# A change to a kernel

A Trainium2 kernel in raw Bass. Each change is traced through the code before it is run; then its result is given, and at the end why.

## The inputs

From the reference program:

~~~python
kernel_name = 'mk_adaln_d1_jaxref_r8_3c0ce7'
~~~

The reference program's inputs, by name, type and shape:

~~~text
L0_attn_hidden_states: float32 [1, 2048, 256]
L0_attn_in_proj_w: float32 [1024, 256]
L0_attn_conv_w: float32 [512, 1, 4]
L0_attn_conv_b: float32 [512]
L0_attn_x_proj_w: float32 [160, 512]
L0_attn_dt_proj_w: float32 [512, 128]
L0_attn_dt_proj_b: float32 [512]
L0_attn_A_log: float32 [512, 16]
L0_attn_D: float32 [512]
L0_attn_out_proj_w: float32 [256, 512]
L0_ffn_gate_w: float32 [64, 256]
L0_ffn_gu_w: float32 [64, 128, 256]
L0_ffn_dp_w: float32 [64, 256, 64]
L0_ffn_sh_gate_w: float32 [64, 256]
L0_ffn_sh_up_w: float32 [64, 256]
L0_ffn_sh_down_w: float32 [256, 64]
L0_ffn_sh_gate1_w: float32 [1, 256]
L0_c: float32 [1, 256]
L0_wmod: float32 [256, 1536]
~~~

## The kernel

This version passes the check below. Parts that the changes do not touch are left out, as marked.

~~~python
from contextlib import ExitStack
import concourse.bass as bass
from concourse import mybir
P = 128
def adaln_mamba_moe(nc, x_in, in_proj, conv_w, conv_b, x_proj, dt_proj, dt_b, a_log, d_skip,
                    out_proj, router, pair_w, cond, wmod, out):
    fp32 = mybir.dt.float32
    bf16 = mybir.dt.bfloat16
    i32 = mybir.dt.int32
    ALU = mybir.AluOpType
    ACT = mybir.ActivationFunctionType
    AX = mybir.AxisListType
    L, H = x_in.shape
    KH = H // P
    DB = conv_b.shape[1]
    TAPS = conv_w.shape[2]
    N = a_log.shape[2]
    R = dt_proj.shape[0]
    E = router.shape[2] - 1
    PAIRS = pair_w.shape[0]
    T = 512
    CH = L // T
    TT = T // P
    EPS = 1e-5
    BODIES = 8
    SLOTS = 4
    HALVES = 2
# ... lines 28 to 37 left out
    ROUND = PIECES + DB
    FREE = 1
    ctx = ExitStack()
    with ctx:
        def sb(name, shape, dt=fp32):
            return ctx.enter_context(nc.sbuf_tensor(name, shape, dt))
        def sem(name):
            return ctx.enter_context(nc.semaphore(name))
# ... lines 46 to 48 left out
        w_xp = sb("w_xp", [P, DB, R + 2 * N])
        w_dt = sb("w_dt", [R, DB * P])
        b_dt = sb("b_dt", [P, DB])
        a_neg = sb("a_neg", [P, DB, N])
        d_sk = sb("d_sk", [P, DB])
        w_out = sb("w_out", [P, DB, H])
        w_rt = sb("w_rt", [P, KH, E + 1])
        ident = sb("ident", [P, P])
        zeros_bf = sb("zeros_bf", [P, T], bf16)
        c_col = sb("c_col", [P, KH])
        c_th = sb("c_th", [P, KH])
# ... lines 60 to 68 stand in the diff
        x_mid = [sb(f"x_mid{i}", [P, TT, H]) for i in range(2)]
        stats = sb("stats", [P, 2 * TT, 6])
        mean_var = sb("mean_var", [P, 2 * TT, 2])
# ... lines 72 to 78 left out
        z_gate = sb("z_gate", [P, DB, T])
        dt = [sb(f"dt{i}", [P, DB, T]) for i in range(2)]
        dtu = sb("dtu", [P, DB, T])
        y = sb("y", [P, DB, T])
        dt_low = sb("dt_low", [R, T])
# ... lines 84 to 90 stand in the diff
        states = sb("states", [P, HALVES, DB, T])
        prod = sb("prod", [P, 2, 2, T])
        carry = sb("carry", [P, DB, N])
        w_gu = sb("w_gu", [P, SLOTS, GU])
        w_down = sb("w_down", [P, SLOTS, H])
        w_rep = sb("w_rep", [P, SLOTS, T])
        d_diag = w_rep[:, :, 0:P]
# ... lines 98 to 102 left out
        o_fm = tmp_b[:, 0:KH, :]
# ... lines 104 to 112 left out
        bank = [ctx.enter_context(nc.psum_tensor(f"bank{i}", [P, T], fp32)) for i in range(8)]
        gate_ps, up_ps, out_ps = bank[0:2], bank[2], bank[4:6]
        b_ps = bank[3]
        b_ps_first = bank[5]
        def b_in_psum(p, i):
            return p == 0 or not (isinstance(i, int) and i == 0)
        def b_bank(p):
            return b_ps_first if p == 0 else b_ps
# ... lines 121 to 126 stand in the diff
            if in_seam(p, i, c, e):
                return bank[5] if p == 1 else bank[3]
            if p == 0:
                return bank[6 + e]
            return bank[1] if i == 0 and e == 0 else bank[6]
# ... lines 132 to 135 left out
        def piece_bank(index):
            if index < PIECES:
                b = (index - KH) % DB if index < KH + DB else index - KH - DB - 1
                return bank[(6, 7, 2, 3)[b]] if KH <= index < KH + DB or KH + DB < index < PIECES - 1 \
                    else bank[5 if index in (1, PIECES - 1) else 4]
            if index < ROUND + PIECES:
                return bank[4]
            return bank[4] if index % ROUND >= PIECES and index % 2 else bank[7]
# ... lines 144 to 148 left out
        logits_ps, w_ps = bank[3], bank[5]
        after_logits = logits_ps[:, 0:TT * (E + 1)].rearrange("p (t e) -> p t e", e=E + 1)
        e_val, sh_th = after_logits[:, :, 0:E], after_logits[:, :, E:E + 1]
# ... lines 152 to 157 stand in the diff
        dve_setup = sem("dve_setup")
        dve_setup_steps = sem("dve_setup_steps")
        silu_c_th = sem("silu_c_th")
        silu_c_rep = sem("silu_c_rep")
        mod_ready = sem("mod_ready")
        setup_done = sem("setup_done")
# ... lines 164 to 169 stand in the diff
        dve_post = sem("dve_post")
        xn_ready = sem("xn_ready")
        xn2_ready = sem("xn2_ready")
        xn2T_ready = sem("xn2T_ready")
        piece_ready = sem("piece_ready")
        piece_read = sem("piece_read")
# ... lines 176 to 182 left out
        u_th_ready = sem("u_th_ready")
        u_ready = sem("u_ready")
        y_started = sem("y_started")
        bc_written = sem("bc_written")
        dt_ready = sem("dt_ready")
        dtu_first = sem("dtu_first")
        dtu_ready = sem("dtu_ready")
        b_arrived = [sem(f"b_arrived{i}") for i in range(HALVES)]
        c_arrived = [sem(f"c_arrived{i}") for i in range(HALVES)]
        b_ps_ready = sem("b_ps_ready")
# ... lines 193 to 227 left out
            eng.wait_ge(signal, value)
            eng.sem_inc(waits_passed, 1)
        SA, CA, GA, SB, CB, GB = range(6)
        def col(j, k):
# ... lines 232 to 238 stand in the diff
            return slice(0, SH) if is_shared(j) else slice(0, P)
        def at_quarters(eng, p, quarter, piece):
            for k in range(QUARTERS):
                quarter(k // SLOTS, k % SLOTS)
                piece(k)
        @block.sync
# ... lines 245 to 264 stand in the diff
                    .then_inc(x_arrived, 16)
            def write_bc(c):
                sp.wait_ge(piece_read, KH + 2 if c == 0 else reads(c * ROUND + PIECES))
                sp.dma_start(bc_dram[c % 2], bc_low[:]).then_inc(bc_written, 16)
            def load_b(p, i, hf):
                before, body = (p - 1, BODIES - 1) if isinstance(i, int) and i == 0 else (p, i - 1)
                if before > 0 and b_in_psum(before, body):
                    wait_alone(sp, b_ps_ready, b_copies(before, body, hf))
                else:
                    wait_alone(sp, dbu_done[hf], (i + p * BODIES) * 2 + FREE)
                sp.dma_start(b_rep[:, hf, :], bc_dram[p % 2][bass.ds(i * HALVES + hf, 1), :].to_broadcast([P, T])) \
                    .then_inc(b_arrived[hf], 16)
            def load_c(p, i, hf):
                wait_alone(sp, prod_done[hf], (i + p * BODIES) * SLOTS + FREE)
                sp.dma_start(c_repl[:, hf, :],
                             bc_dram[p % 2][bass.ds(i * HALVES + hf + N, 1), :].to_broadcast([P, T])) \
                    .then_inc(c_arrived[hf], 16)
            def load_gate_up(m, j, s):
                if not isinstance(j, int) or j >= SLOTS:
                    sp.wait_ge(up_ready, j - SLOTS + m * PAIRS + 1)
                elif m > 0:
                    sp.wait_ge(up_ready, m * PAIRS - (SLOTS - j) % SLOTS)
                else:
                    sp.wait_ge(conv_ready, 2 * DB)
                sp.dma_start(w_gu[:, s, :], pair_w[bass.ds(j, 1), :, 0:GU].rearrange("a p n -> (a p) n")) \
                    .then_inc(gu_arrived[s], 16)
            def load_down(m, j, s, before):
                wait_alone(sp, pair_done[s], m * LOADS[s] + before + FREE)
                sp.dma_start(w_down[:, s, :], pair_w[bass.ds(j, 1), :, GU:].rearrange("a p n -> (a p) n")) \
                    .then_inc(down_arrived[s], 16)
            def load_routing(m, j, s):
                for e in range(2):
                    sp.dma_start(w_rep[64 * e:64 * e + 64, s, :],
                                 w_dram[m % 2][bass.ds(j * 2 + e, 1), :].to_broadcast([64, T])) \
                        .then_inc(wrep_arrived[s], 16)
            def store(m):
                sp.wait_ge(out_ready, (m + 1) * (TT // 2))
# ... lines 302 to 314 stand in the diff
                    loaded = p > 0 and i == 0
                    if scan and c == 0 and not loaded:
                        load_b(p, i, 1)
                    elif scan and c == 2 and not (isinstance(i, int) and i == BODIES - 1):
                        load_b(p, i + 1, 0)
                    if moe and isinstance(i, int) and i == 1 and c == 0:
                        sp.wait_ge(w_written, 16 * (m + 1))
                        for j in range(SLOTS):
                            load_routing(m, j, j)
                    if scan and c % 2 == 0 and not loaded:
                        load_c(p, i, c // 2)
                    if moe and not (isinstance(i, int) and i <= 1):
# ... lines 327 to 348 left out
                if p + 1 < CH:
                    sp.wait_ge(bc_written, 16 * (p + 2))
# ... lines 351 to 360 left out
            sp.wait_ge(stored, 16 * CH + FREE)
            sp.wait_ge(w_written, 16 * CH)
            sp.wait_ge(bc_written, 16 * CH)
        @block.gpsimd
        def _(pool):
            for signal in prod_done + carry_saved:
                pool.sem_inc(signal, FREE)
            nc.gpsimd.memset(ident[:], 0.0).then_inc(ident_ready, 1)
            pool.wait_ge(ident_ready, 1)
            nc.gpsimd.affine_select(out=ident[:], in_=ident[:], compare_op=ALU.not_equal, fill=1.0, base=0,
                                    pattern=[[-1, P]], channel_multiplier=1).then_inc(ident_ready, 1)
            def make_dtu(p):
# ... lines 373 to 375 left out
                for half in range(1 if p == 0 else 0, 2):
                    blocks = slice(2 * half, 2 * half + 2)
                    pool.wait_ge(dt_ready, p * DB + 2 * half + 2)
                    nc.gpsimd.tensor_tensor(dtu[:, blocks, :], dt[p % 2][:, blocks, :], u[:, blocks, :],
                                            ALU.mult).then_inc(dtu_ready, 1)
            def quarter(p, i, c):
# ... lines 382 to 386 left out
                for e in range(2):
                    d = 2 * r + e
                    pool.wait_ge(scan_done, g * 2 * SLOTS + 2 * c + e + 1 + 2 * FREE)
                    nc.gpsimd.tensor_tensor(prod[:, r, e, :], states[:, hf, d, :], c_repl[:, hf, :],
                                            ALU.mult).then_inc(prod_done[hf], 1)
# ... lines 392 to 394 left out
                    if p > 0:
                        pool.wait_ge(y_started, p)
                        pool.wait_ge(prod_done[hf], g * SLOTS + d + 1 + FREE)
                        nc.gpsimd.tensor_tensor(y[:, d, :], y[:, d, :], prod[:, r, e, :],
                                                ALU.add).then_inc(acc_done, 1)
            def shared_inputs(i):
                pool.wait_ge(b_arrived[1], (i + 1) * 16)
                pool.wait_ge(scan_done, i * 2 * SLOTS + 2 * FREE)
                nc.gpsimd.tensor_tensor(d_bu_shared[:], dtu[:, 2:4, :],
                                        b_rep[:, 1:2, :].to_broadcast([P, 2, T]), ALU.mult) \
# ... lines 405 to 418 stand in the diff
                for c in range(SLOTS):
# ... lines 420 to 425 stand in the diff
                    for c in range(SLOTS):
# ... lines 427 to 434 stand in the diff
                    .then_inc(done, 1)
            def gate_piece(p, k):
                if 1 <= k < 1 + DB:
                    b = k - 1
                    index = p * ROUND + PIECES + b
                    if b == 0:
                        if p > 0:
                            sca.wait_ge(attn_ready, p * (TT // 2))
                    sca.wait_ge(piece_ready, index + 1)
                    nc.scalar.activation(tmp_c[:, b, :], piece_bank(index)[:], ACT.Tanh, scale=0.5) \
                        .then_inc(z_ready, 1)
            def pre_piece(c, k):
                first = c * ROUND
# ... lines 448 to 451 left out
                for b in range(DB):
                    _, tap_slot, _, tanh_slot, _ = conv_slots(c, b)
                    ps = piece_bank(first + KH + b)
                    if k == tanh_slot:
                        sca.wait_ge(conv_ready, c * DB + b + 1)
                        nc.scalar.activation(tmp_b[:, b, :], ps[:], ACT.Tanh).then_inc(u_th_ready, 1)
                for b in range(DB):
                    _, tap_slot, _, tanh_slot, _ = conv_slots(c, b)
                    ps = piece_bank(first + KH + b)
                    if k == tap_slot:
                        sca.wait_ge(piece_ready, first + KH + b + 1)
# ... lines 463 to 465 left out
                        nc.scalar.activation(ps[:], ps[:], ACT.Identity, bias=b_conv[:, b:b + 1],
                                             scale=w_conv[:, b, TAPS - 1:TAPS]).then_inc(tap_ready, 1)
                if 6 <= k < 6 + KH:
                    index = first + k - 6
                    sca.wait_ge(piece_ready, index + 1)
                    modulate(h_attn, piece_bank(index), CA, SA, k - 6, piece_read)
                elif k == 18:
                    index = first + KH + DB
                    sca.wait_ge(piece_ready, index + 1)
                    nc.scalar.activation(dt_low[:], piece_bank(index)[:], ACT.Copy).then_inc(piece_read, 1)
                elif 20 <= k < 20 + DB:
                    b = k - 20
                    index = first + KH + DB + 1 + b
                    sca.wait_ge(piece_ready, index + 1)
                    nc.scalar.activation(dt[c % 2][:, b, :], piece_bank(index)[:], ACT.Identity,
                                         bias=b_dt[:, b:b + 1]).then_inc(piece_read, 1)
                elif k == 25:
# ... lines 483 to 485 left out
                    sca.wait_ge(piece_ready, index + 1)
                    nc.scalar.activation(bc_low[:], piece_bank(index)[0:2 * N, :], ACT.Copy) \
                        .then_inc(piece_read, 1)
            def softplus(c):
                sca.wait_ge(piece_read, reads(c * ROUND + PIECES))
# ... lines 491 to 494 left out
            def start_y(p):
                sca.wait_ge(gated, p * DB)
                sca.wait_ge(u_ready, (p + 1) * DB)
                for b in range(DB):
                    last = nc.scalar.activation(y[:, b, :], u[:, b, :], ACT.Copy, scale=d_sk[:, b:b + 1])
                last.then_inc(y_started, 1)
            def decay(p, i, c, e):
                unit = (i + p * BODIES) * 2 * SLOTS + 2 * c + e
                d = 2 * (c % 2) + e
                sca.wait_ge(scan_done, unit - da_banks(p, i, c, e) + 1 + 2 * FREE)
                nc.scalar.activation(da_bank(p, i, c, e)[:], dt[p % 2][:, d, :], ACT.Exp,
# ... lines 506 to 512 stand in the diff
                nc.scalar.activation(b_bank(p)[:], b_rep[:, hf, :], ACT.Copy).then_inc(b_ps_ready, 1)
            def pair_tanh(m, j, q):
# ... lines 515 to 517 left out
                nc.scalar.activation(act[rows, q, :], gate_ps[q][rows, :], ACT.Tanh, scale=0.5).then_inc(th_ready, 1)
            def outputs(m):
                for k in range(KH):
                    sca.wait_ge(o_ready, m * KH + k + 1)
                    nc.scalar.activation(o_fm[:, k, :], out_ps[k][:], ACT.Copy,
                                         scale=gb_col[:, k:k + 1]).then_inc(ofm_ready, 1)
            def router(p, k):
# ... lines 525 to 531 left out
                elif k == 2:
# ... lines 533 to 538 left out
            def first_chunk():
                def take_conv(b):
                    ps = piece_bank(KH + b)
                    sca.wait_ge(piece_ready, KH + b + 1)
                    if b == 0:
                        sca.wait_ge(hist_saved, 1)
                    nc.scalar.activation(u_raw[:, b, TAPS - 1:], ps[:], ACT.Copy).then_inc(u_raw_ready, 1)
# ... lines 546 to 566 stand in the diff
                sca.wait_ge(piece_ready, KH + DB + 2)
                nc.scalar.activation(bc_low[:], piece_bank(PIECES - 1)[0:2 * N, :], ACT.Copy).then_inc(piece_read, 1)
                for b in range(DB):
                    sca.wait_ge(piece_ready, KH + DB + 2 + b + 1)
                    nc.scalar.activation(dt[0][:, b, :], piece_bank(KH + DB + 1 + b)[:], ACT.Softplus,
                                         bias=b_dt[:, b:b + 1]).then_inc(dt_ready, 1)
# ... lines 573 to 584 stand in the diff
                    return p + 1 < CH and k in (AHEAD if moe else AHEAD_FIRST)
                def quarter(i, c):
                    if scan and moe and i == 0:
                        if c == 0:
                            decay(p, 0, 2, 1)
                        elif c == 1:
                            decay(p, 0, 3, 0)
                            decay(p, 0, 3, 1)
                        elif c == 3:
                            first_decay(1, 0)
                        return
                    if scan and not (runs_ahead(i * SLOTS + c - 1) or moe and i == 1 and c == 0):
                        first_decay(i, c)
                    if moe and i > 0:
                        pair_tanh(m, (i - 1) * SLOTS + c, c % 2)
                    if scan:
                        decay(p, i, c, 1)
# ... lines 602 to 611 stand in the diff
                    sca.wait_ge(dt_ready, DB)
                at_quarters(sca, p, quarter, piece)
                late = list(range(PAIRS - LATE, PAIRS)) if moe else []
                for j in late[:1]:
                    pair_tanh(m, j, j % 2)
                if p + 1 < CH:
                    softplus(p + 1)
                    nc.scalar.activation(c_th[:], c_th[:], ACT.Exp)
                for j in late[1:3]:
                    pair_tanh(m, j, j % 2)
                if p + 1 < CH:
# ... lines 623 to 625 left out
                    start_y(p + 1)
                    decay(p + 1, 0, 0, 1)
# ... lines 628 to 633 stand in the diff
                        modulate(h_moe, bank[6 + k], CB, SB, k, moe_ready)
                if p + 1 < CH:
                    sca.wait_ge(moe_ready, p * KH + 1)
                    decay(p + 1, 0, 1, 1)
                    if moe:
                        sca.wait_ge(inter_ready, p * PAIRS + 1)
                    decay(p + 1, 0, 2, 0)
                if moe:
                    outputs(m)
        @block.vector
        def _(dve):
            v = nc.vector
            def steps(counted, base):
                count = [base]
                def step(ins):
                    ins.then_inc(counted, 1)
                    count[0] += 1
                def sync():
                    dve.wait_ge(counted, count[0])
                return step, sync
            step, sync = steps(dve_setup_steps, 0)
# ... lines 655 to 663 left out
            def norm_root(step, sync, first, end):
                cols = slice(first, end)
# ... lines 666 to 682 left out
            def norm_apply(dst, src, first, ready):
                for t in range(TT):
                    last = v.tensor_scalar(dst[:, t, :], src[:, t, :], mean_var[:, first + t, 0:1],
                                           rstd[:, first + t:first + t + 1], ALU.subtract, ALU.mult)
                last.then_inc(ready, 1)
            def setup():
# ... lines 689 to 693 left out
                step(v.memset(carry[:], 0.0))
                step(v.memset(u_raw[:, :, T:T + TAPS - 1], 0.0))
                step(v.memset(w_tok[:], 0.0))
                step(v.memset(ones[:], 1.0))
                dve.wait_ge(silu_c_th, 1)
                step(v.scalar_tensor_tensor(c_col[:], c_th[:], 1.0, c_col[:], ALU.add, ALU.mult))
                sync()
                step(v.tensor_scalar(c_col[:], c_col[:], 0.5, None, ALU.mult))
                sync()
                for k in range(KH):
                    last = v.tensor_scalar(c_rep[:, k, :], ones[:], c_col[:, k:k + 1], None, ALU.mult)
                last.then_inc(silu_c_rep, 1)
            def setup_attention():
                dve.wait_ge(mod_ready, 1)
                v.tensor_copy(mod_col[:, SA * KH:SA * KH + KH], gate_ps[0][:, SA * KH:SA * KH + KH])
# ... lines 709 to 740 stand in the diff
                if 1 <= k < 1 + DB:
                    b = k - 1
                    dve.wait_ge(z_ready, p * DB + b + 1)
                    v.scalar_tensor_tensor(z_gate[:, b, :], tmp_c[:, b, :], 1.0,
                                           piece_bank(p * ROUND + PIECES + b)[:], ALU.add, ALU.mult) \
                        .then_inc(z_read, 1)
            def pre_piece(c, k):
                for b in range(DB):
# ... lines 749 to 755 stand in the diff
                    _, _, conv_slot, _, u_slot = conv_slots(c, b)
                    ps = piece_bank(c * ROUND + KH + b)
                    if k == conv_slot and c != 1:
                        dve.wait_ge(tap_ready, c * DB + b + 1)
                        for tap in range(TAPS - 1):
                            ins = v.scalar_tensor_tensor(ps[:], u_raw[:, b, tap:tap + T], w_conv[:, b, tap:tap + 1],
                                                         ps[:], ALU.mult, ALU.add)
# ... lines 763 to 767 left out
            def inputs(p, i, c):
# ... lines 769 to 776 left out
                    return
                in_psum = b_in_psum(p, i)
# ... lines 779 to 785 stand in the diff
                v.tensor_tensor(d_bu[:, r], dtu[:, 2 * r:2 * r + 2, :],
                                b_row.to_broadcast([P, 2, T]), ALU.mult) \
                    .then_inc(dbu_done[hf], 1)
            def unit(p, i, c, e):
# ... lines 790 to 798 left out
                v.tensor_tensor_scan(states[:, hf, d, :], da_bank(p, i, c, e)[:], d_input[:, e, :],
                                     carry[:, d, bass.ds(i * HALVES + hf, 1)], ALU.mult, ALU.add) \
# ... lines 801 to 806 left out
            def pair_up(m, j, q):
# ... lines 808 to 811 left out
                v.tensor_tensor(gate_ps[q][rows, :], act[rows, q, :], up, ALU.mult).then_inc(product_ready, 1)
            def pair_weigh(m, j, s, arrivals):
# ... lines 814 to 819 left out
                v.tensor_tensor(inter[rows, q, :], gate_ps[q][rows, :], w_rep[rows, s, :], ALU.mult).then_inc(inter_ready, 1)
# ... lines 821 to 827 left out
            def gating(p):
# ... lines 829 to 833 left out
                for b in range(DB):
                    v.scalar_tensor_tensor(tmp_c[:, b, :], bank[b][:] if p == 0 else y[:, b, :], 0.5,
                                           z_gate[:, b, :], ALU.mult, ALU.mult).then_inc(gated, 1)
            def next_stats(c):
                dve.wait_ge(xn_ready, c)
                dve.wait_ge(x_arrived, (c + 1) * 16)
                norm_stats(post_step, post_sync, x_tok[c % 3], TT)
            def residual(p):
# ... lines 842 to 844 left out
                for k in range(TT // 2):
                    tiles = slice(2 * k, 2 * k + 2)
                    dve.wait_ge(attn_ready, p * (TT // 2) + k + 1)
                    v.tensor_tensor(x[:, tiles, :], bank[6 + k][:].rearrange("p (t h) -> p t h", h=H),
                                    x_tok[p % 3][:, tiles, :], ALU.add).then_inc(x_free, 1)
# ... lines 850 to 858 left out
            def router(p, k):
                if k == 0:
# ... lines 861 to 867 left out
                    v.tensor_scalar(neg_max[:], top8[:, :, 0], -1.0, None, ALU.mult).then_inc(negmax_ready, 1)
# ... lines 869 to 872 left out
                elif k == 1:
# ... lines 874 to 882 left out
                    for t in range(TT):
                        last = v.tensor_scalar(w_tok[:, t, 0:E], e_val[:, t, :], e_sum[:, t:t + 1], 0.5,
                                               ALU.mult, ALU.mult)
# ... lines 886 to 890 left out
            def first_chunk():
                def conv(b):
                    dve.wait_ge(tap_ready, b + 1)
                    ps = piece_bank(KH + b)
                    for tap in range(TAPS - 1):
                        ins = v.scalar_tensor_tensor(ps[:], u_raw[:, b, tap:tap + T], w_conv[:, b, tap:tap + 1],
                                                     ps[:], ALU.mult, ALU.add)
                        if tap < TAPS - 2:
                            pre_step(ins)
# ... lines 900 to 909 stand in the diff
                norm_stats(pre_step, pre_sync, x_tok[0], TT)
# ... lines 911 to 932 stand in the diff
                scan, moe = p < CH, p > 0
                m = p - 1
                def quarter(i, c):
                    pair = moe and not (isinstance(i, int) and i == 0)
# ... lines 937 to 942 stand in the diff
                        unit(p, i, c, 1)
                    elif not scan:
# ... lines 945 to 948 left out
                    elif i == 0:
# ... lines 950 to 952 left out
                        elif c < SLOTS - 1:
# ... lines 954 to 1012 left out
                if p + 2 < CH:
                    dve.wait_ge(piece_ready, (p + 1) * ROUND + KH)
                    norm_apply(x_norm_in, x_tok[(p + 2) % 3], TT, xn_ready)
            finish(CH - 1)
        @block.tensor
        def _(pe):
            mm = nc.tensor.matmul
            def setup():
                for signal in pair_done + summed:
                    pe.sem_inc(signal, FREE)
                pe.wait_ge(zeros_ready, 1)
# ... lines 1024 to 1043 stand in the diff
                last.then_inc(mod_ready, 1)
            def piece_free(index):
                done = index - pieces_in_flight(index)
# ... lines 1047 to 1049 left out
                if KH <= last < KH + DB:
                    pe.wait_ge(u_ready, c * DB + last - KH + 1)
                elif last >= PIECES:
                    pe.wait_ge(z_read, c * DB + last - PIECES + 1)
                else:
                    pe.wait_ge(piece_read, reads(done))
            def in_proj_piece(index, b):
# ... lines 1057 to 1060 left out
                last.then_inc(piece_ready, 1)
            def gate_piece(p, k):
                if k < DB:
                    in_proj_piece(p * ROUND + PIECES + k, DB + k)
            def pre_piece(c, k):
                first = c * ROUND
                if 5 <= k < 5 + KH:
# ... lines 1068 to 1070 left out
                    pe.wait_ge(xn_ready, c + 1)
# ... lines 1072 to 1074 left out
                    last.then_inc(piece_ready, 1)
                for b in range(DB):
                    if k == conv_slots(c, b)[0]:
                        if b == 0:
                            pe.wait_ge(piece_read, reads(first + KH))
# ... lines 1080 to 1088 left out
                if k in (17, 23):
# ... lines 1090 to 1092 left out
                    dst = piece_bank(index)[:] if k == 17 else piece_bank(index)[0:2 * N, :]
                    for b in range(DB):
                        pe.wait_ge(u_ready, c * DB + b + 1)
                        last = mm(dst, w_xp[:, b, rows], u[:, b, :], start=(b == 0), stop=(b == DB - 1))
                    last.then_inc(piece_ready, 1)
                elif 19 <= k < 19 + DB:
# ... lines 1099 to 1101 left out
                    pe.wait_ge(piece_read, reads(first + KH + DB + 1))
                    mm(piece_bank(index)[:], w_dt[:, b * P:(b + 1) * P], dt_low[:], start=True, stop=True) \
                        .then_inc(piece_ready, 1)
# ... lines 1105 to 1148 left out
            def sum_states(i, c):
                hf, r = c // 2, c % 2
                pe.wait_ge(prod_done[hf], i * SLOTS + 2 * r + 2 + FREE)
                for e in range(2):
                    last = mm(bank[2 * r + e][:], ident[:], prod[:, r, e, :], start=False, stop=False,
                              skip_group_check=True)
# ... lines 1155 to 1165 left out
            def attn_out(p):
                if p == 0:
                    pe.wait_ge(w_out_gated, 1)
# ... lines 1169 to 1193 left out
            def router(p, k):
# ... lines 1195 to 1204 left out
            def first_chunk():
                def project(b, rows, dst):
                    return mm(dst, w_xp[:, b, rows], u[:, b, :], start=(b == 0), stop=(b == DB - 1))
                for kh in range(KH):
                    pe.wait_ge(xn_ready, 1)
                    for t in range(TT):
                        last = nc.tensor.transpose(piece_bank(kh)[:, t * P:(t + 1) * P],
                                                   x_norm_in[:, t, kh * P:(kh + 1) * P], ident[:])
                    last.then_inc(piece_ready, 1)
                pe.wait_ge(piece_read, KH)
                pe.wait_ge(conv_in, 16 * 3)
                for b in range(DB):
                    for kh in range(KH):
                        last = mm(piece_bank(KH + b)[:], w_in[:, kh, b * P:(b + 1) * P], h_attn[:, kh, :],
# ... lines 1219 to 1225 stand in the diff
                    low_done = project(b, slice(0, R), low)
                    if b == DB - 1:
                        low_done.then_inc(piece_ready, 1)
# ... lines 1229 to 1248 stand in the diff
                def quarter(i, c):
                    if moe and not (isinstance(i, int) and i == 0):
                        t = (c + 1) % SLOTS
# ... lines 1252 to 1255 left out
                def piece(k):
                    if moe:
# ... lines 1258 to 1264 left out
                        router(m, k)
                        if k == 1:
                            keep_busy(w_ps, 6)
                        elif k == SLOTS:
                            pe.wait_ge(w_fm_ready, p)
                            if scan:
                                pe.wait_ge(z_read, (p + 1) * DB)
# ... lines 1272 to 1277 stand in the diff
                        gate_piece(p, k)
                    if p + 1 < CH:
                        pre_piece(p + 1, k - 1)
                at_quarters(pe, p, quarter, piece)
                if not moe:
                    sum_states(BODIES - 1, SLOTS - 1)
                    keep_busy(bank[4], 14)
                last = PAIRS - 1
                if moe:
# ... lines 1287 to 1290 left out
                if scan:
# ... lines 1292 to 1309 left out
def kernel(**inputs):
# ... lines 1311 to 1316 left out
    def cols(a):
# ... lines 1318 to 1320 left out
    E, I2, H = gu.shape
# ... lines 1322 to 1354 left out
~~~

## The check

Each version is built for the chip and then run in the instruction-level simulator with its race detector on. The run must end, and the outputs must be finite and agree with the reference within bounds. A version can fail by a data race, a semaphore race, a deadlock, NaN or inf, wrong values, a read of memory that it has not written, or a refusal by the build. The simulator fills memory that was never written with NaN and refuses most reads of bytes that still belong to an earlier tile. The race detector takes semaphore waits and drains, with what follows from them, as order. Queue order serves between TensorE's matmuls and transposes, except in the row-tile case below; on another engine it does not order a compute instruction's write after an earlier compute instruction's read, whatever the distance. It also counts as data races, when nothing orders them, two engines on one PSUM bank and 32-partition quadrant, reads included; two matmuls from different row tiles of one tiling mode into one bank and quadrant; and two Pool instructions in which different Q7 cores both read or both write the same 16 partitions, the cores being counted from each operand's start partition. A wait on an engine's compute instruction covers its earlier compute instructions. Most reads of SBUF or PSUM bytes last written under another tensor's name are refused, padding included.

## Change 1, to the kernel above

~~~diff
--- before.py
+++ after.py
@@ -60,9 +60,9 @@
         c_rep = sb("c_rep", [P, KH, P])
         ones = sb("ones", [P, P])
         mod_col = sb("mod_col", [P, 6 * KH])
-        ga_row = sb("ga_row", [P, 1, H])
-        gb_col = sb("gb_col", [P, KH])
-        gb_tmp = sb("gb_tmp", [P, KH])
+        g_row = sb("g_row", [P, 1, H + KH])
+        g_tmp = sb("g_tmp", [P, 1, H + KH])
+        gb_col = g_row[:, 0, H:H + KH]
         x_tok = [sb(f"x_tok{i}", [P, TT, H]) for i in range(3)]
         x_norm = sb("x_norm", [P, TT, H])
         x_norm_in = sb("x_norm_in", [P, TT, H])
@@ -84,7 +84,6 @@
         bc_low = sb("bc_low", [2 * N, T])
         tmp_b = sb("tmp_b", [P, DB, T])
         tmp_c = sb("tmp_c", [P, DB, T])
-        ga_tmp = z_gate[:, 0:1, 0:H]
         b_rep = sb("b_rep", [P, HALVES, T])
         c_repl = sb("c_repl", [P, HALVES, T])
         d_bu = sb("d_bu", [P, 2, 2, T])
@@ -121,6 +120,8 @@
         def b_copies(p, i, hf):
             before = 0 if p == 0 else BODIES + (p - 1) * (BODIES - 1) - 1
             return (before + i) * HALVES + hf + 1
+        def b_loads(g, hf):
+            return g + hf
         def in_seam(p, i, c, e):
             return p > 0 and i == 0 and (c, e) in ((0, 0), (0, 1), (1, 0))
         def da_bank(p, i, c, e):
@@ -152,6 +153,7 @@
         out_t_ps = (bank[0], bank[2])
         cond_in = sem("cond_in")
         conv_in = sem("conv_in")
+        a_in = sem("a_in")
         weights_in = sem("weights_in")
         waits_passed = sem("waits_passed")
         ident_ready = sem("ident_ready")
@@ -164,6 +166,7 @@
         w_out_gated = sem("w_out_gated")
         zeros_ready = sem("zeros_ready")
         a_ready = sem("a_ready")
+        skip_diag_ready = sem("skip_diag_ready")
         x_arrived = sem("x_arrived")
         x_free = sem("x_free")
         dve_pre = sem("dve_pre")
@@ -232,7 +235,7 @@
             return mod_col[:, j * KH + k:j * KH + k + 1]
         def wmod_sb(k):
             return (y, dtu)[k][:].rearrange("p d t -> p (d t)")[:, 0:6 * H]
-        NLOAD = 16 * (KH + 7)
+        NLOAD = 16 * (KH + 6)
         def is_shared(j):
             return isinstance(j, int) and j == PAIRS - 1
         def rows_of(j):
@@ -245,20 +248,14 @@
         def _(sp):
             sp.sem_inc(stored, FREE)
             sp.dma_start(c_col[:], cond).then_inc(cond_in, 16)
+            sp.dma_start(a_neg[:], a_log).then_inc(a_in, 16)
             sp.dma_start(x_tok[0][:], x_in[0:T, :].rearrange("(t p) h -> p t h", p=P)).then_inc(x_arrived, 16)
             for k in range(KH):
                 sp.dma_start(wmod_sb(k)[:, 0:2 * H], wmod[:, k, 0:2 * H]).then_inc(cond_in, 16)
             for dst, src in [(w_conv, conv_w), (b_conv, conv_b), (w_in, in_proj)]:
                 sp.dma_start(dst[:], src).then_inc(conv_in, 16)
-            for dst, src in [(w_xp, x_proj), (w_dt, dt_proj), (b_dt, dt_b), (a_neg, a_log), (d_sk, d_skip)]:
-                sp.dma_start(dst[:], src).then_inc(weights_in, 16)
-            for k in range(KH):
-                sp.dma_start(wmod_sb(k)[:, 2 * H:], wmod[:, k, 2 * H:]).then_inc(weights_in, 16)
-            for dst, src in [(w_out, out_proj), (w_rt, router)]:
-                sp.dma_start(dst[:], src).then_inc(weights_in, 16)
             def load_x(c):
-                if c >= 2:
-                    sp.wait_ge(x_arrived, c * 16)
+                sp.wait_ge(x_arrived, c * 16)
                 if c >= 3:
                     sp.wait_ge(x_free, (c - 2) * (TT // 2))
                 sp.dma_start(x_tok[c % 3][:], x_in[bass.ts(c, T), :].rearrange("(t p) h -> p t h", p=P)) \
@@ -302,13 +299,18 @@
                 sp.dma_start(out[bass.ts(m, T), :].rearrange("(t p) h -> p t h", p=P), x_mid[m % 2][:]) \
                     .then_inc(stored, 16)
             load_x(1)
+            for dst, src in [(w_xp, x_proj), (w_dt, dt_proj), (b_dt, dt_b), (d_sk, d_skip)]:
+                sp.dma_start(dst[:], src).then_inc(weights_in, 16)
+            for k in range(KH):
+                sp.dma_start(wmod_sb(k)[:, 2 * H:], wmod[:, k, 2 * H:]).then_inc(weights_in, 16)
+            for dst, src in [(w_out, out_proj), (w_rt, router)]:
+                sp.dma_start(dst[:], src).then_inc(weights_in, 16)
             write_bc(0)
             for p in range(CH + 1):
                 m = p - 1
                 scan, moe = p < CH, p > 0
                 if p == 0:
                     sp.wait_ge(bc_written, 16)
-                    load_b(0, 0, 0)
                 if p + 2 < CH:
                     load_x(p + 2)
                 def quarter(i, c):
@@ -405,14 +407,15 @@
                     .then_inc(dbu_shared, 1)
             pool.wait_ge(ident_ready, 2)
             pool.wait_ge(dve_setup, 1)
+            pool.wait_ge(xn_ready, 2)
+            pool.wait_ge(weights_in, NLOAD)
+            for b in range(DB):
+                nc.gpsimd.tensor_scalar(d_diag[:, b, :], ident[:], d_sk[:, b:b + 1], None, ALU.mult) \
+                    .then_inc(skip_diag_ready, 1)
             for b in range(DB):
                 for tap in range(TAPS - 1):
                     nc.gpsimd.tensor_scalar(conv_diag(b, tap), ident[:], w_conv[:, b, tap:tap + 1], None, ALU.mult) \
                         .then_inc(diag_ready, 1)
-            pool.wait_ge(setup_done, 1)
-            pool.wait_ge(weights_in, NLOAD)
-            nc.gpsimd.tensor_tensor(w_out[:], w_out[:], ga_row[:].to_broadcast([P, DB, H]), ALU.mult) \
-                .then_inc(w_out_gated, 1)
             make_dtu(0)
             pool.wait_ge(dtu_ready, 1)
             for i in range(BODIES):
@@ -420,6 +423,10 @@
                     if c == 1:
                         shared_inputs(i)
                     quarter(0, i, c)
+                    if i == 1 and c == SLOTS - 1:
+                        pool.wait_ge(setup_done, 1)
+                        nc.gpsimd.tensor_tensor(w_out[:], w_out[:], g_row[:, :, 0:H].to_broadcast([P, DB, H]),
+                                                ALU.mult).then_inc(w_out_gated, 1)
             for p in range(1, CH):
                 make_dtu(p)
                 for i in range(BODIES):
@@ -427,8 +434,12 @@
                         quarter(p, i, c)
         @block.scalar
         def _(sca):
+            sca.wait_ge(a_in, 16)
+            nc.scalar.activation(a_neg[:], a_neg[:], ACT.Exp).then_inc(a_ready, 1)
             sca.wait_ge(cond_in, 16 * (KH + 1))
             nc.scalar.activation(c_th[:], c_col[:], ACT.Tanh, scale=0.5).then_inc(silu_c_th, 1)
+            sca.wait_ge(silu_c_rep, 1)
+            nc.scalar.activation(c_th[:], c_th[:], ACT.Silu)
             sca.wait_ge(dve_setup, 1)
             def modulate(dst, ps, cj, sj, k, done):
                 nc.scalar.activation(dst[:, k, :], ps[:], ACT.Identity, bias=col(sj, k), scale=col(cj, k)) \
@@ -506,7 +517,7 @@
                                      scale=a_neg[:, d, bass.ds(i * HALVES + c // 2, 1)]).then_inc(da_ready, 1)
             def copy_b(p, i, hf):
                 g = i + p * BODIES
-                sca.wait_ge(b_arrived[hf], (g + 1) * 16)
+                sca.wait_ge(b_arrived[hf], b_loads(g, hf) * 16)
                 sca.wait_ge(dbu_done[1 - hf], (g + hf) * 2 + FREE)
                 if p > 0 and i == 1 and hf == 0:
                     sca.wait_ge(wtok_ready, p)
@@ -546,21 +557,20 @@
                     sca.wait_ge(u_raw_ready, b + 1)
                     nc.scalar.activation(ps[:], ps[:], ACT.Identity, bias=b_conv[:, b:b + 1],
                                          scale=w_conv[:, b, TAPS - 1:TAPS]).then_inc(tap_ready, 1)
-                def tanh_u(b):
+                def silu_u(b):
                     sca.wait_ge(conv_ready, b + 1)
-                    nc.scalar.activation(tmp_b[:, b, :], piece_bank(KH + b)[:], ACT.Tanh).then_inc(u_th_ready, 1)
+                    nc.scalar.activation(u[:, b, :], piece_bank(KH + b)[:], ACT.Silu, scale=2.0).then_inc(u_ready, 1)
                 for kh in range(KH):
                     sca.wait_ge(piece_ready, kh + 1)
                     modulate(h_attn, piece_bank(kh), CA, SA, kh, piece_read)
                 take_conv(0)
                 take_conv(1)
+                for b in range(2, DB):
+                    silu_u(b - 2)
+                    take_conv(b)
+                silu_u(DB - 2)
+                silu_u(DB - 1)
                 sca.wait_ge(weights_in, NLOAD)
-                nc.scalar.activation(a_neg[:], a_neg[:], ACT.Exp).then_inc(a_ready, 1)
-                for b in range(2, DB):
-                    tanh_u(b - 2)
-                    take_conv(b)
-                tanh_u(DB - 2)
-                tanh_u(DB - 1)
                 nc.scalar.activation(c_th[:], c_th[:], ACT.Softplus)
                 sca.wait_ge(piece_ready, KH + DB + 1)
                 nc.scalar.activation(dt_low[:], piece_bank(KH + DB)[:], ACT.Copy).then_inc(piece_read, 1)
@@ -573,12 +583,11 @@
                 sca.wait_ge(dt_ready, DB)
                 sca.sem_inc(piece_read, DB)
             first_chunk()
-            sca.wait_ge(setup_done, 1)
             for p in range(CH + 1):
                 scan, moe = p < CH, p > 0
                 m = p - 1
                 def first_decay(i, c):
-                    if c % 2 == 0 and b_in_psum(p, i):
+                    if c % 2 == 0 and b_in_psum(p, i) and (p > 0 or i > 0 or c > 0):
                         copy_b(p, i, c // 2)
                     decay(p, i, c, 0)
                 def runs_ahead(k):
@@ -602,10 +611,10 @@
                 def piece(k):
                     if scan and runs_ahead(k):
                         first_decay((k + 1) // SLOTS, (k + 1) % SLOTS)
+                    if scan:
+                        gate_piece(p, k)
                     if moe:
                         router(m, k)
-                    if scan:
-                        gate_piece(p, k)
                     if p + 1 < CH:
                         pre_piece(p + 1, k - 1)
                 if not moe:
@@ -628,6 +637,8 @@
                     decay(p + 1, 0, 1, 0)
                 for j in late[3:]:
                     pair_tanh(m, j, j % 2)
+                if p == 0:
+                    sca.wait_ge(setup_done, 1)
                 if scan:
                     for k in range(KH):
                         sca.wait_ge(xn2T_ready, p * KH + k + 1)
@@ -709,32 +720,26 @@
                 step(v.tensor_scalar(mod_col[:, CA * KH:CA * KH + KH], gate_ps[0][:, CA * KH:CA * KH + KH],
                                      1.0, None, ALU.add))
                 sync()
+                dve.wait_ge(a_ready, 1)
+                step(v.tensor_scalar(a_neg[:], a_neg[:], -1.0, None, ALU.mult))
                 dve.wait_ge(conv_in, 16 * 3)
                 step(v.tensor_scalar(w_conv[:], w_conv[:], 0.5, None, ALU.mult))
                 step(v.tensor_scalar(b_conv[:], b_conv[:], 0.5, None, ALU.mult))
                 sync()
                 dve.sem_inc(dve_setup, 1)
             def setup_rest():
-                dve.wait_ge(a_ready, 1)
-                dve.wait_ge(ident_ready, 2)
-                for b in range(DB):
-                    step(v.tensor_scalar(d_diag[:, b, :], ident[:], d_sk[:, b:b + 1], None, ALU.mult))
-                step(v.tensor_scalar(a_neg[:], a_neg[:], -1.0, None, ALU.mult))
                 dve.wait_ge(mod_ready, 2)
-                step(v.tensor_copy(mod_col[:, SB * KH:], gate_ps[0][:, SB * KH:6 * KH]))
-                step(v.tensor_copy(ga_row[:, 0, :], gate_ps[1][:, 0:H]))
+                raw = gate_ps[1][:, 0:H + KH].rearrange("p (a h) -> p a h", a=1)
+                cols = gate_ps[1][:, H + KH:H + 3 * KH]
+                step(v.tensor_scalar(g_tmp[:], raw, 0.0, 2.0, ALU.is_ge, ALU.mult))
                 sync()
-                step(v.tensor_scalar(mod_col[:, CB * KH:CB * KH + KH], mod_col[:, CB * KH:CB * KH + KH],
-                                     1.0, None, ALU.add))
-                g_col = mod_col[:, GB * KH:GB * KH + KH]
-                for g, tmp, dst in ((ga_row[:], ga_tmp, ga_row[:]), (g_col, gb_tmp[:], gb_col[:])):
-                    step(v.tensor_scalar(tmp, g, 0.0, 2.0, ALU.is_ge, ALU.mult))
-                    sync()
-                    step(v.scalar_tensor_tensor(dst, g, -1.0, g, ALU.mult, ALU.max))
-                    sync()
-                    step(v.tensor_scalar(dst, dst, 0.25, None, ALU.max))
-                    sync()
-                    step(v.scalar_tensor_tensor(dst, tmp, -1.0, dst, ALU.add, ALU.mult))
+                step(v.scalar_tensor_tensor(g_row[:], g_tmp[:], -1.0, raw, ALU.add, ALU.mult))
+                step(v.tensor_copy(mod_col[:, SB * KH:SB * KH + KH], cols[:, 0:KH]))
+                step(v.tensor_scalar(mod_col[:, CB * KH:CB * KH + KH], cols[:, KH:2 * KH], 1.0, None, ALU.add))
+                sync()
+                step(v.tensor_scalar(g_row[:], g_row[:], 0.25, None, ALU.max))
+                sync()
+                step(v.scalar_tensor_tensor(g_row[:], g_tmp[:], -1.0, g_row[:], ALU.add, ALU.mult))
                 sync()
                 dve.sem_inc(setup_done, 1)
             def gate_piece(p, k):
@@ -749,7 +754,7 @@
                     _, _, conv_slot, _, u_slot = conv_slots(c, b)
                     ps = piece_bank(c * ROUND + KH + b)
                     if k == u_slot:
-                        dve.wait_ge(u_th_ready, c * DB + b + 1)
+                        dve.wait_ge(u_th_ready, (c - 1) * DB + b + 1)
                         v.scalar_tensor_tensor(u[:, b, :], tmp_b[:, b, :], 1.0, ps[:], ALU.add, ALU.mult) \
                             .then_inc(u_ready, 1)
                 for b in range(DB):
@@ -779,7 +784,7 @@
                 if r == 0 and in_psum:
                     dve.wait_ge(b_ps_ready, b_copies(p, i, hf))
                 elif r == 0:
-                    dve.wait_ge(b_arrived[hf], (g + 1) * 16)
+                    dve.wait_ge(b_arrived[hf], b_loads(g, hf) * 16)
                 b_row = b_bank(p)[:].rearrange("p (a t) -> p a t", a=1) if in_psum else b_rep[:, hf:hf + 1, :]
                 if p > 0 or i > 0 or c > 1:
                     dve.wait_ge(scan_done, g * 2 * SLOTS + 2 * c - 2 + 2 * FREE)
@@ -900,10 +905,6 @@
                             pre_sync()
                         else:
                             ins.then_inc(conv_ready, 1)
-                def silu(b):
-                    dve.wait_ge(u_th_ready, b + 1)
-                    v.scalar_tensor_tensor(u[:, b, :], tmp_b[:, b, :], 1.0, piece_bank(KH + b)[:], ALU.add, ALU.mult) \
-                        .then_inc(u_ready, 1)
                 dve.wait_ge(dve_setup_steps, 4)
                 v.tensor_copy(u_raw[:, :, 0:TAPS - 1], u_raw[:, :, T:T + TAPS - 1]).then_inc(hist_saved, 1)
                 dve.wait_ge(x_arrived, 16)
@@ -911,22 +912,17 @@
                 norm_root(pre_step, pre_sync, TT, 2 * TT)
                 norm_apply(x_norm_in, x_tok[0], TT, xn_ready)
                 setup_attention()
-                conv(0)
-                conv(1)
-                for b in range(2, DB):
-                    silu(b - 2)
-                    conv(b)
-                silu(DB - 2)
-                silu(DB - 1)
                 dve.wait_ge(xn_ready, 1)
                 dve.wait_ge(x_arrived, 2 * 16)
                 norm_stats(pre_step, pre_sync, x_tok[1], TT)
-                setup_rest()
                 norm_root(pre_step, pre_sync, TT, 2 * TT)
+                dve.wait_ge(piece_ready, KH)
+                norm_apply(x_norm_in, x_tok[1], TT, xn_ready)
+                for b in range(DB):
+                    conv(b)
+                dve.wait_ge(u_ready, 2)
                 dve.wait_ge(dt_ready, 2)
                 v.tensor_tensor(dtu[:, 0:2, :], dt[0][:, 0:2, :], u[:, 0:2, :], ALU.mult).then_inc(dtu_first, 1)
-                dve.wait_ge(piece_ready, KH)
-                norm_apply(x_norm_in, x_tok[1], TT, xn_ready)
             setup()
             first_chunk()
             for p in range(CH + 1):
@@ -937,6 +933,8 @@
                     j = (i - 1) * SLOTS + c
                     if not moe:
                         inputs(p, i, c)
+                        if i == 0 and c == 1:
+                            setup_rest()
                         if i > 0 or c > 0:
                             beside(i * SLOTS + c - 1)
                         unit(p, i, c, 0)
@@ -1024,20 +1022,21 @@
                 keep_busy(bank[7], 8)
                 pe.wait_ge(cond_in, 16 * (KH + 1))
                 pe.wait_ge(silu_c_rep, 1)
-                modulation(SA, GA).then_inc(mod_ready, 1)
+                modulation(gate_ps[0], SA, GA).then_inc(mod_ready, 1)
                 keep_busy(bank[7], 8)
                 pe.wait_ge(ident_ready, 2)
             def keep_busy(ps, count):
                 for _ in range(count):
                     mm(ps[:], zeros_bf[:, 0:P], zeros_bf[:], start=True, stop=True)
-            def modulation(first, end):
+            def modulation(dst, first, end):
                 for j in range(first * KH, end * KH):
                     for k in range(KH):
-                        last = mm(gate_ps[0][:, j:j + 1], wmod_sb(k)[:, j * P:(j + 1) * P], c_rep[:, k, 0:1],
-                                  start=(k == 0), stop=(k == KH - 1))
+                        last = mm(dst[:, j - first * KH:j - first * KH + 1], wmod_sb(k)[:, j * P:(j + 1) * P],
+                                  c_rep[:, k, 0:1], start=(k == 0), stop=(k == KH - 1))
                 return last
-            def modulation_rows():
-                modulation(GB, 6)
+            def modulation_rest():
+                modulation(gate_ps[1][:, H:], GB, 6)
+                modulation(gate_ps[1][:, H + 2 * KH:], CB, CB + 1)
                 for k in range(KH):
                     last = mm(gate_ps[1][:, 0:H], c_rep[:, k, :], wmod_sb(k)[:, GA * H:(GA + 1) * H],
                               start=(k == 0), stop=(k == KH - 1))
@@ -1219,7 +1218,6 @@
                                   start=(kh == 0), stop=(kh == KH - 1))
                     last.then_inc(piece_ready, 1)
                 pe.wait_ge(weights_in, NLOAD)
-                pe.wait_ge(dve_setup, 1)
                 low, bc = piece_bank(KH + DB)[:], piece_bank(PIECES - 1)[0:2 * N, :]
                 for b in range(DB):
                     pe.wait_ge(u_ready, b + 1)
@@ -1229,20 +1227,23 @@
                     bc_done = project(b, slice(R, R + 2 * N), bc)
                     if b == DB - 1:
                         bc_done.then_inc(piece_ready, 1)
-                    elif b < DB - 2:
-                        modulation(SB + b, SB + b + 1)
-                    else:
-                        modulation_rows()
+                modulation(gate_ps[1][:, H + KH:], SB, SB + 1)
                 pe.wait_ge(piece_read, KH + 1)
                 for b in range(DB):
                     mm(piece_bank(KH + DB + 1 + b)[:], w_dt[:, b * P:(b + 1) * P], dt_low[:], start=True, stop=True) \
                         .then_inc(piece_ready, 1)
+                pe.wait_ge(piece_read, KH + 2)
+                pe.wait_ge(dve_setup_steps, 4)
+                mm(b_bank(0)[:], ones[0:1, :], bc_low[0:1, :], start=True, stop=True).then_inc(b_ps_ready, 1)
+                modulation_rest()
             setup()
             first_chunk()
-            pe.wait_ge(setup_done, 1)
-            pe.wait_ge(piece_read, KH + 2 + DB)
-            for b in range(DB):
-                mm(bank[b][:], d_diag[:, b, :], u[:, b, :], start=True, stop=False, skip_group_check=True)
+            def open_first_sums():
+                pe.wait_ge(setup_done, 1)
+                pe.wait_ge(skip_diag_ready, DB)
+                pe.wait_ge(piece_read, KH + 2 + DB)
+                for b in range(DB):
+                    mm(bank[b][:], d_diag[:, b, :], u[:, b, :], start=True, stop=False, skip_group_check=True)
             for p in range(CH + 1):
                 scan, moe = p < CH, p > 0
                 m = p - 1
@@ -1272,6 +1273,8 @@
                             open_sums(out_ps)
                             if not scan:
                                 keep_busy(bank[7], 14)
+                    if not moe and k == 1:
+                        open_first_sums()
                     if not moe and k > 0:
                         sum_states((k - 1) // SLOTS, (k - 1) % SLOTS)
                     if scan:
~~~

### Trace

1. Hunks in order.
 - `ga_row`, `gb_col` and `gb_tmp` become `g_row`/`g_tmp` [P,1,H+KH], with `gb_col` a view. `ga_tmp` (a view of `z_gate`) goes.
 - `b_loads` is new and changes the `b_arrived` counts. `a_in` and `skip_diag_ready` are new, and `NLOAD` drops by 16.
 - SP: `a_log` moves to the front, the other weights follow `load_x(1)`, and `load_b(0,0,0)` is removed.
 - Pool: builds `d_diag` (in `w_rep`), and its `setup_done` wait and the `w_out` scaling move to after quarter (0,1,3).
 - Scalar: early Exp of `a_neg`, an extra Silu on `c_th`, `silu_u` writes `u` directly, the first `copy_b` is skipped, the `setup_done` wait moves, and `gate_piece` goes before `router`.
 - DVE: `a_neg` negated in `setup_attention`, `setup_rest` moved into quarter (0,1), the SiLU steps dropped, the order of norm and conv changed.
 - PE: `modulation` takes a destination, `modulation_rest` runs after the `w_dt` products, a one-row matmul fills `b_bank(0)` = bank 5, and `open_first_sums` is delayed.

2. Is the gate view complete? `gate_ps[1]` has raw gates at 0:H (GA) and H:H+KH (GB), SB at H+KH, CB at H+2KH. `cols[:, 0:KH]` is SB and `cols[:, KH:2 * KH]` is CB, which matches the three `modulation` destinations. Each group finishes before the next starts, so a later `start` in bank 1 clears only bits, not finished data (the Trainium skill, PSUM page). DVE takes one PSUM input per instruction, which is legal. The sequence gives |g|, then max 0.25, then the sign. Closed.

3. Do the `b_arrived` counts agree? Half 0 has no load at g=0, so at g=1 one load has been issued and `b_loads(1,0)` = 1. Half 1 at g=0 gives 1. At g=8, half 0 has had seven loads in p=0 plus the one for (1,0), so 8 if the left-out seam lines issue that load as before. Pool's `b_arrived[1]` count of i+1 is unchanged. Closed on the printed lines.

4. Can two increments meet the first `b_ps_ready` wait? DVE waits for 1, given by the PE matmul. The scalar's first copy is (0,0,1), and it waits for `dbu_done[0]` ≥ 2+FREE, which needs both DVE products that themselves waited for that 1. So PE comes first. Bank 5 held the bc piece, and PE waits for `piece_read` KH+2, meaning `bc_low` has been copied. `ones` is covered by `dve_setup_steps` ≥ 4, and by `silu_c_rep`, which PE waited for earlier. Closed.

5. `NLOAD`: four weights, KH modulation tails and two more give KH+6. SP's `load_x(1)` now waits for `x_arrived` 16, which the first load supplies. `a_neg`: `a_in`, scalar Exp, `a_ready`, DVE negation, `sync()`, `dve_setup`, which the scalar waits for before any decay. Closed.

6. `c_th`: Tanh, then DVE reads it, then `silu_c_rep`, then Silu in place. The wait covers both the DVE read and the earlier scalar write. Before the later Softplus, waits on `conv_ready` follow from scalar `tap_ready` increments and so cover the Silu. `silu_u` uses scale 2.0 on a convolution whose weights were halved, so it gives SiLU of the full value, as (tanh+1) times the half did. Closed.

7. Where does the moved `modulation_rest` read? `wmod_sb(k)` is `(y, dtu)[k][:].rearrange("p d t -> p (d t)")[:, 0:6 * H]`. Two entries make KH = 2 and H = 256. With T = 512, blocks of `dtu` are flat 0:512, 512:1024, 1024:1536, 1536:2048. The codes are SA,CA,GA,SB,CB,GB = 0..5.
 - GA row matmul, k=1: `wmod_sb(k)[:, GA * H:(GA + 1) * H]` reads `dtu` flat 512:768, in block 1.
 - SB reads 768:1024, in block 1.
 - CB reads 1024:1280 and GB reads 1280:1536, both in block 2.

8. Who overwrites those bytes? DVE in `first_chunk` runs `v.tensor_tensor(dtu[:, 0:2, :], ...)`, writing flat 0:1024. Pool's `make_dtu(0)` with `half` = 1 writes `dtu[:, 2:4, :]`, flat 1024:2048.

9. Does anything order DVE's write after PE's GA read? In the old code DVE ran `setup_rest()` first, whose `dve.wait_ge(mod_ready, 2)` covered the PE modulation. In the new code `setup_rest()` is called from quarter (0,1), after the `dtu` write.
 - The waits left just before the write are `u_ready` 2 and `dt_ready` 2. The second is given by scalar Softplus number 2, which waited for `piece_ready` KH+DB+4, the PE's second `w_dt` matmul.
 - On the PE queue, the four `w_dt` matmuls come first, then `pe.wait_ge(piece_read, KH + 2)`, the `ones` matmul and only then `modulation_rest()`.
 - So `dt_ready` ≥ 2 covers PE up to the second `w_dt` product and no further. The SB read, which stands before the `w_dt` products, is covered. The GA read is not.

10. Could an earlier DVE wait cover it? The earlier ones include `x_arrived`, `piece_ready` KH, `tap_ready` and `mod_ready` 1 (from `setup`). None of DVE's earlier waits needs PE work from `modulation_rest`. No reverse edge exists either: PE takes no wait on `dtu_first` before the GA matmul. The engines run in parallel and synchronise only through semaphores (the Trainium skill, architecture page), so this PE read and this DVE write are unordered. On the clock PE may well read first, with two Softplus passes between, but that distance is not an order the check accepts. Finding: a data race on `dtu` block 1.

11. Is Pool's write ordered? Its `setup_done` wait used to precede `make_dtu(0)` and now stands after quarter (0,1,3). The printed waits before the block 2:4 write are `ident_ready` 1 and 2, `dve_setup` 1, `xn_ready` 2, `weights_in` and `dt_ready` 4; the last covers PE only through the fourth `w_dt` product, before GB and CB are read from block 2. Lines 373 to 375 of `make_dtu` are left out, so this second instance is not certain. The DVE instance has all its lines of `first_chunk` printed.

12. Remaining places. `y` holds k=0, but for p=0 the accumulation uses banks 0 to 3, and the first printed write of `y`, `start_y(1)`, needs `gated`, far later. `d_diag` in `w_rep` is signalled by `skip_diag_ready`, which `open_first_sums` waits for. No deadlock shows: `open_first_sums` at k=1 waits for `setup_done`, which DVE gives in quarter (0,1) after `mod_ready` 2, and PE has already issued that. `w_out_gated` comes after quarter (0,1,3) and is waited for only in `attn_out(0)`.

13. Weighing. No new operand looks illegal, and the counters agree. The moved modulation reads weights parked in `dtu` while DVE, now without its `mod_ready` 2 wait, writes over them. The missing order holds on every schedule, and Pool's write probably adds a second case. Wrong values would need PE to be late. The forecast is a data race report.

Verdict before the run: it fails with a data race (chance of passing: 6 in 100).

### Result

The version failed with a data race.

~~~text
RaceCondition: Single-core race (core 0)
WRITE(dtu) without proper synchronization with prior op READ(dtu) which is PE instruction #59, but this WRITE is only synchronized with PE instructions through #56.
Prior Instruction I-7263 :  PE Matmult out=[dt.float32@bank1_set+256:[[512, 128], [1, 1]]] in=[dt.float32@c_rep_set+128:[[256, 128], [1, 1]], dt.float32@dtu_set+1280:[[2048, 128], [1, 128]]] start_tensor_calc=False stop_tensor_calc=True tile_size=(128, 128) tile_position=(0, 0) 
Current Instruction I-1440 :  PL TensorTensor wait:S[dt_ready]>=4 out=[dt.float32@dtu_set+1024:[[2048, 128], [1, 1024]]] in=[dt.float32@dt0_set+1024:[[2048, 128], [1, 1024]], dt.float32@u_set+1024:[[2048, 128], [1, 1024]]] op=AluOpType.mult  update:S[dtu_ready]++1
~~~

## Trying a fix

Step 11's Pool case is the one reported: PE #59 is the first GB product with k=1, reading `dtu` from 1280; `dt_ready` 4 orders PE only through #56, the last `w_dt` product. Step 9's DVE write needs the same `mod_ready` 2 wait.

~~~diff
--- before.py
+++ after.py
@@ -417,4 +417,5 @@
                     nc.gpsimd.tensor_scalar(conv_diag(b, tap), ident[:], w_conv[:, b, tap:tap + 1], None, ALU.mult) \
                         .then_inc(diag_ready, 1)
+            pool.wait_ge(mod_ready, 2)
             make_dtu(0)
             pool.wait_ge(dtu_ready, 1)
@@ -922,4 +923,5 @@
                     conv(b)
                 dve.wait_ge(u_ready, 2)
+                dve.wait_ge(mod_ready, 2)
                 dve.wait_ge(dt_ready, 2)
                 v.tensor_tensor(dtu[:, 0:2, :], dt[0][:, 0:2, :], u[:, 0:2, :], ALU.mult).then_inc(dtu_first, 1)
~~~

The second `mod_ready` increment likely sits on the last matmul of `modulation_rest`, as `setup_rest` already expects, so both `dtu` writes then follow every weight read. No cycle appears: PE reaches it after `bc_low` is copied, needing neither product. The remaining risk is a fault hidden behind this one, in the left-out seam loads or the reordered scalar pieces; passing is more likely than not. Chance of passing: 77 in 100.

The patched version passed the check.

The run confirms that with both `mod_ready` 2 waits the check finds no race; neither hunk was run alone, and the patched version was not run on a chip. The patch cures the fault: both `dtu` products follow the weight reads. It gives up their overlap with `modulation_rest`. Pool also waits for the GA product, which reads outside its blocks. That the second increment ends `modulation_rest` is printed: `last.then_inc(mod_ready, 1)` stands right after its GA loop.

## Why change 1 failed

The rule comes from the check and the architecture page of the Trainium skill: engines are ordered only by semaphores, and unsynchronised access to the same memory is a real hazard.

Before the change, Pool waited for `setup_done` ahead of `make_dtu(0)`, and `setup_done` followed `mod_ready` 2.

On a chip, four Softplus passes probably let PE read first, but nothing guarantees it; harm is not settled (not run).

The trace in hindsight. The forecast was right. Steps 7 and 8 decided it by placing the GB read under Pool's write, and step 11 found the missing wait.

The trace led with the DVE write of `dtu[:, 0:2, :]` against the GA read at 512:768; the message reports the Pool instance that step 11 called "not certain". That doubt rested on left-out lines of `make_dtu` and is now settled. The DVE race follows from the printed lines but was not reported; the patched version closes it with its own wait, which no run tested alone.

Step 3 and the end of step 12 rest partly on left-out lines; the patched version's pass agrees with them.

To carry over. When a setup stage or the wait on it moves later, list every buffer that stage borrows as scratch, and check that each later write to that buffer is still ordered after the stage's last read of the bytes it overwrites.
